# A change to a kernel

A Trainium2 kernel in raw Bass. Each change is traced through the code before it is run; then its result is given, and at the end why.

## The inputs

From the reference program:

~~~python
kernel_name = 'mk_perceiver_d1_seqx_r2_06c047'
~~~

The reference program's inputs, by name, type and shape:

~~~text
x: float32 [2, 128, 512]
ctx_1024: float32 [2, 2048, 512]
L0_xattn_Wq: float32 [512, 512]
L0_xattn_bq: float32 [512]
L0_xattn_Wk: float32 [512, 512]
L0_xattn_bk: float32 [512]
L0_xattn_Wv: float32 [512, 512]
L0_xattn_bv: float32 [512]
L0_xattn_Wo: float32 [512, 512]
L0_xattn_bo: float32 [512]
L0_attn_wq: float32 [512, 512]
L0_attn_bq: float32 [512]
L0_attn_wk: float32 [512, 512]
L0_attn_bk: float32 [512]
L0_attn_wv: float32 [512, 512]
L0_attn_bv: float32 [512]
L0_attn_wo: float32 [512, 512]
L0_attn_bo: float32 [512]
L0_attn_gamma: float32 [512]
L0_attn_beta: float32 [512]
L0_ffn_W_router: float32 [512, 4]
L0_ffn_W1: float32 [4, 512, 2048]
L0_ffn_b1: float32 [4, 2048]
L0_ffn_Wo: float32 [2048, 512]
L0_ffn_bo: float32 [512]
L0_ffn_ln_gamma: float32 [512]
L0_ffn_ln_beta: float32 [512]
~~~

## The kernel

This version passes the check below.

~~~python
from contextlib import ExitStack
import concourse.bass as bass
from concourse import mybir
F32 = mybir.dt.float32
F32R = mybir.dt.float32r
ALU = mybir.AluOpType
ACT = mybir.ActivationFunctionType
AX = mybir.AxisListType
P = 128
KB = 1024
EPS = 1e-5
EPS_FFN = 1e-12
def perceiver_block(nc, a, out):
    B, T, D = a["x"].shape
    S = a["ctxT"].shape[0] // B * a["ctxT"].shape[3]
    H = 16
    DH = D // H
    KT = D // P
    HPG = P // DH
    G = H // HPG
    CH = a["ctxT"].shape[3]
    C = S // CH
    JT = CH // P
    NKT = S // P
    TOK = B * T
    E = a["W_router"].shape[2]
    I = a["W1"].shape[2]
    IT = I // P
    IC = I // CH
    NW1 = E * KT
    SCALE = float(DH) ** -0.5
    NH2 = B * H
    TPH = T // H
    G2 = NH2 // HPG
    assert G == JT and T == P and TPH * H == P and KT == G and IC * B == 8
    with ExitStack() as ctx:
        base = -(-nc.sbuf_base // 32) * 32
        ctx.enter_context(nc.sbuf_tensor("arena", [P, (207 * KB) // 4], F32))
        def at(name, shape, dtype, kb):
            return nc.alloc_sbuf_tensor_at(name, shape, dtype, offset=base + int(kb * KB))
        def sem(name):
            return ctx.enter_context(nc.semaphore(name))
        wkH = at("wkH", [P, KT, D], F32R, 0)
        wkL = at("wkL", [P, KT, D], F32R, 8)
        wvH = at("wvH", [P, KT, D], F32R, 16)
        wvL = at("wvL", [P, KT, D], F32R, 24)
        raw = at("raw", [P, KT, CH], F32, 32)
        ctxH = [at(f"ctxH{i}", [P, KT, CH], F32R, 40 + 8 * i) for i in range(2)]
        ctxL = [at(f"ctxL{i}", [P, KT, CH], F32R, 56 + 8 * i) for i in range(2)]
        PT = at("PT", [P, HPG, NKT, T], F32, 40)
        kH = at("kH", [P, G, S], F32R, 72)
        kL = at("kL", [P, G, S], F32R, 104)
        V = at("V", [P, NKT, D], F32, 136)
        Pm = [at(f"Pm{i}", [P, S], F32, kb) for i, kb in enumerate((168, 32))]
        qmH = at("qmH", [P, G, HPG, T], F32R, 176)
        qmL = at("qmL", [P, G, HPG, T], F32R, 184)
        x = at("x_sb", [P, B, D], F32, 192)
        qT = at("qT", [P, G, TOK], F32, 196)
        attnT = at("attnT", [P, G, TOK], F32, 200)
        ident = at("ident", [P, P], F32, 204)
        RT = at("RT", [P, T], F32, 204.5)
        rexp = at("rexp", [P, HPG, DH], F32, 205)
        small = at("small", [P, 384], F32, 205.5)
        wq = at("wq", [P, KT, D], F32, 136)
        wk_raw = at("wk_raw", [P, KT, D], F32, 144)
        wv_raw = at("wv_raw", [P, KT, D], F32, 152)
        xn = at("xn", [P, B, D], F32, 160)
        xnT = at("xnT", [P, KT, TOK], F32, 164)
        wo = at("wo", [P, KT, D], F32, 0)
        wq2 = at("wq2", [P, KT, D], F32, 8)
        wk2 = at("wk2", [P, KT, D], F32, 16)
        wv2 = at("wv2", [P, KT, D], F32, 24)
        wo2 = at("wo2", [P, KT, D], F32, 32)
        woF = at("woF", [P, IT, D], F32, 0)
        qkvn = at("qkvn", [P, B, 3, D], F32, 40)
        yT = at("yT", [P, KT, TOK], F32, 52)
        y = at("y", [P, B, D], F32, 56)
        cn = at("cn", [P, B, D], F32, 60)
        cT = at("cT", [P, KT, TOK], F32, 64)
        u = at("u", [P, B, D], F32, 68)
        yTH = at("yTH", [P, KT, TOK], F32R, 40)
        yTL = at("yTL", [P, KT, TOK], F32R, 44)
        resid = at("resid", [P, B, D], F32, 60)
        hidT = at("hidT", [P, IT, TOK], F32, 40)
        w1raw = [at(f"w1raw{i}", [P, I], F32, 72 + 8 * i) for i in range(2)]
        w1H = [at(f"w1H{i}", [P, I], F32R, 88 + 16 * i) for i in range(2)]
        w1L = [at(f"w1L{i}", [P, I], F32R, 96 + 16 * i) for i in range(2)]
        P2 = at("P2", [P, NH2, P], F32, 104)
        rows = at("rows", [P, 8, D], F32, 120)
        KM = at("KM", [P, G2, HPG, P], F32, 136)
        PT2 = at("PT2", [P, NH2, P], F32, 152)
        qkvp = at("qkvp", [P, B, 3, H, DH], F32, 168)
        c2 = [at(f"c2_{b}", [P, H, DH], F32, 168 + 6 * b) for b in range(B)]
        V2 = at("V2", [P, NH2, DH + 1], F32, 180)
        QT2 = at("QT2", [P, G2, P], F32, 185)
        zH = at("zH", [P, NW1, TOK], F32R, 136)
        zL = at("zL", [P, NW1, TOK], F32R, 152)
        b1raw = at("b1raw", [E, I], F32, 8)
        b1H = at("b1H", [E, I], F32R, 168)
        b1L = at("b1L", [E, I], F32R, 176)
        mask = at("mask", [P, E, TOK], F32, 185)
        ohT = at("ohT", [E, B, P], F32R, 189.5)
        wr = at("wr", [P, KT, E], F32, 191)
        hid = at("hid", [P, B, I], F32, 168)
        rowsA = at("rowsA", [P, 2, D], F32, 196)
        x2 = at("x2", [P, B, D], F32, 200)
        col = [0]
        def cols(n):
            col[0] += n
            assert col[0] <= 384
            return small[:, col[0] - n:col[0]]
        NLN = 5 * B
        stats = cols(NLN * 6).rearrange("p (n s) -> p n s", n=NLN)
        meanvar = cols(NLN * 2).rearrange("p (n s) -> p n s", n=NLN)
        vareps = cols(NLN)
        rstd = cols(NLN)
        minus_half = cols(1)
        bqs = cols(G)
        bias3 = cols(3 * G).rearrange("p (k g) -> p k g", k=3)
        mx = cols(2 * C).rearrange("p (k c) -> p k c", k=2)
        nmax = cols(2)
        den = cols(H * C).rearrange("p (h c) -> p h c", h=H)
        dsum = cols(HPG)
        recip = cols(HPG)
        mx2 = cols(NH2)
        recip2 = cols(NH2)
        logit = cols(B * E).rearrange("p (b e) -> p b e", b=B)
        lmax = cols(B)
        order = cols(E)
        rank = cols(B * E).rearrange("p (b e) -> p b e", b=B)
        rmax = cols(B)
        onehot = cols(B * E).rearrange("p (b e) -> p b e", b=B)
        ps = ctx.enter_context(nc.psum_tensor("ps", [P, 8, CH], F32))
        SB = 4
        PT_BANKS = (4, 5, 6)
        PT_ACT, PT_DVE = (0, 2), (1, 3)
        PV_BANK = 7
        QKV_BANKS = (4, 5, 6, 7, 0, 1)
        QK2_BANKS = (2, 0)
        CT_BANKS = (2, 0)
        x_in, wq_in, wk_in, wv_in, bias_in = (sem(n) for n in ("x_in", "wq_in", "wk_in", "wv_in", "bias_in"))
        raw_in = sem("raw_in")
        wo_in, wqkv2_in, wo2_in, rowsA_in, rows_in, w1_in0, w1_in1, woF_in, wr_in, b1_in = (
            sem(n) for n in ("wo_in", "wqkv2_in", "wo2_in", "rowsA_in", "rows_in", "w1_in0", "w1_in1", "woF_in", "wr_in", "b1_in"))
        w1_in = [w1_in0, w1_in1]
        ident_done, zero_done, half_done = sem("ident_done"), sem("zero_done"), sem("half_done")
        var_done, rstd_done, norm_done = sem("var_done"), sem("rstd_done"), sem("norm_done")
        xT_mm, xT_done, q_mm = sem("xT_mm"), sem("xT_done"), sem("q_mm")
        wk_split, wv_hi, wv_split, bq_scaled = sem("wk_split"), sem("wv_hi"), sem("wv_split"), sem("bq_scaled")
        ctx_hi, ctx_split = sem("ctx_hi"), sem("ctx_split")
        k_mm, k_hi, k_lo = sem("k_mm"), sem("k_hi"), sem("k_lo")
        v_mm = sem("v_mm")
        v_done = sem("v_done")
        qm_hi, qm_done = sem("qm_hi"), sem("qm_done")
        s_mm, max_part, max_done = sem("s_mm"), sem("max_part"), sem("max_done")
        exp_done, t_mm = sem("exp_done"), sem("t_mm")
        pt_act, pt_dve = sem("pt_act"), sem("pt_dve")
        pv_mm, rexp_done, r_mm, r_copied, o_done = (
            sem(n) for n in ("pv_mm", "rexp_done", "r_mm", "r_copied", "o_done"))
        dve_step = sem("dve_step")
        wo_mm, yT_mm, yT_done, qkv_mm, qkv_ready = (sem(n) for n in ("wo_mm", "yT_mm", "yT_done", "qkv_mm", "qkv_ready"))
        c2_ready, ones_ready, v2_ready, q2T_mm, k2T_mm = (sem(n) for n in ("c2_ready", "ones_ready", "v2_ready", "q2T_mm", "k2T_mm"))
        qt2_ready, km_zero, km_ready, s2_mm, sub2_done = (sem(n) for n in ("qt2_ready", "km_zero", "km_ready", "s2_mm", "sub2_done"))
        exp2_done, p2T_mm, pt2_act, pt2_dve, pv2_mm = (sem(n) for n in ("exp2_done", "p2T_mm", "pt2_act", "pt2_dve", "pv2_mm"))
        cT_mm, cT_done, o2_mm, x2T_mm, x2T_done = (sem(n) for n in ("cT_mm", "cT_done", "o2_mm", "x2T_mm", "x2T_done"))
        logit_mm, z_ready, ohT_mm, ohT_ready, zT_mm = (sem(n) for n in ("logit_mm", "z_ready", "ohT_mm", "ohT_ready", "zT_mm"))
        z_hi, z_split, w1_hi, w1_split, b1_hi = (sem(n) for n in ("z_hi", "z_split", "w1_hi", "w1_split", "b1_hi"))
        b1_split, w1_tile, w1_mm, gelu_done, hT_mm = (sem(n) for n in ("b1_split", "w1_tile", "w1_mm", "gelu_done", "hT_mm"))
        hT_act, hT_dve, f_mm, out_ready, stored = (sem(n) for n in ("hT_act", "hT_dve", "f_mm", "out_ready", "stored"))
        yT_hi, yT_lo, mask_mm, mask_done, resid_done = (
            sem(n) for n in ("yT_hi", "yT_lo", "mask_mm", "mask_done", "resid_done"))
        qkv_out, qkv_in = [sem(f"qkv_out{b}") for b in range(B)], [sem(f"qkv_in{b}") for b in range(B)]
        c2_out, c2_in = [sem(f"c2_out{b}") for b in range(B)], [sem(f"c2_in{b}") for b in range(B)]
        qkv_dram = nc.dram_tensor("qkv_dram", [B, 3, T, D], F32, kind="Internal").ap()
        c_dram = nc.dram_tensor("c_dram", [B, T, D], F32, kind="Internal").ap()
        qkv_by_token = [qkv_dram[b].rearrange("k t n -> t k n") for b in range(B)]
        qkv_by_position = [qkv_dram[b].rearrange("k (h t) (c d) -> (t c) k h d", t=TPH, d=DH) for b in range(B)]
        c_by_position = [c_dram[b].rearrange("(h t) (c d) -> (t c) h d", t=TPH, d=DH) for b in range(B)]
        block = ctx.enter_context(nc.Block())
        @block.sync
        def _(sp):
            sp.dma_start(x[:], a["x"].rearrange("b t d -> t b d")).then_inc(x_in, 16)
            sp.dma_start(bias3, a["bias3"]).then_inc(bias_in, 16)
            sp.dma_start(wk_raw[:], a["xWk"]).then_inc(wk_in, 16)
            sp.dma_start(wq[:], a["xWq"]).then_inc(wq_in, 16)
            sp.dma_start(raw[:], a["ctxT"][0]).then_inc(raw_in, 16)
            sp.dma_start(wv_raw[:], a["xWv"]).then_inc(wv_in, 16)
            for b in range(B):
                if b:
                    sp.wait_ge(t_mm, b * (H * C))
                    sp.dma_start(raw[:], a["ctxT"][b * C]).then_inc(raw_in, 16)
                with sp.Fori(b * C + 1, (b + 1) * C) as k:
                    sp.wait_ge(ctx_split, k)
                    sp.dma_start(raw[:], a["ctxT"][bass.ds(k, 1)].rearrange("a p k s -> (a p) k s")).then_inc(raw_in, 16)
            sp.wait_ge(v_mm, B * C * JT)
            sp.wait_ge(ctx_split, B * C)
            for t, n, s in ((wo, "xWo", wo_in), (wq2, "wq", wqkv2_in), (wk2, "wk", wqkv2_in),
                            (wv2, "wv", wqkv2_in)):
                sp.dma_start(t[:], a[n]).then_inc(s, 16)
            sp.wait_ge(qm_done, B * HPG)
            for n in range(2):
                sp.dma_start(rowsA[:, n, :], a["rows"][n:n + 1, :].to_broadcast([P, D])).then_inc(rowsA_in, 16)
            sp.wait_ge(s_mm, B * H * C)
            sp.dma_start(wr[:], a["W_router"]).then_inc(wr_in, 16)
            for n in range(8):
                sp.dma_start(rows[:, n, :], a["rows"][2 + n:3 + n, :].to_broadcast([P, D])).then_inc(rows_in, 16)
            w1_v = a["W1"].rearrange("e (k p) i -> (e k) p i", p=P)
            for n in range(2):
                sp.dma_start(w1raw[n][:], w1_v[n]).then_inc(w1_in[n], 16)
            sp.wait_ge(t_mm, B * H * C)
            sp.dma_start(wo2[:], a["wo"]).then_inc(wo2_in, 16)
            for b in range(B):
                sp.wait_ge(qkv_ready, 3 * (b + 1))
                sp.dma_start(qkv_by_token[b], qkvn[:, b, :, :]).then_inc(qkv_out[b], 16)
                sp.wait_ge(qkv_out[b], 16)
                sp.dma_start(qkvp[:, b, :, :, :], qkv_by_position[b]).then_inc(qkv_in[b], 16)
            sp.dma_start(b1raw[:], a["b1"]).then_inc(b1_in, 16)
            for b in range(B):
                sp.wait_ge(c2_ready, b + 1)
                sp.dma_start(c_by_position[b], c2[b][:]).then_inc(c2_out[b], 16)
                sp.wait_ge(c2_out[b], 16)
                sp.dma_start(cn[:, b, :], c_dram[b]).then_inc(c2_in[b], 16)
            for n in range(2, NW1):
                sp.wait_ge(w1_split, n - 1)
                sp.dma_start(w1raw[n % 2][:], w1_v[n]).then_inc(w1_in[n % 2], 16)
                if n == 3:
                    sp.wait_ge(o2_mm, B)
                    sp.wait_ge(b1_split, 2)
                    sp.dma_start(woF[:], a["ffn_Wo"]).then_inc(woF_in, 16)
            for b in range(B):
                sp.wait_ge(out_ready, b + 1)
                sp.dma_start(out[b], u[:, b, :]).then_inc(stored, 16)
            sp.wait_ge(stored, 16 * B)
        @block.gpsimd
        def _(pool):
            pool.memset(ident[:], 0.0).then_inc(ident_done, 1)
            pool.memset(minus_half, -0.5).then_inc(half_done, 1)
            pool.memset(qmH[:].bitcast(F32), 0.0).then_inc(zero_done, 1)
            pool.memset(qmL[:].bitcast(F32), 0.0).then_inc(zero_done, 1)
            for e in range(E):
                pool.memset(order[:, e:e + 1], float(E - e)).then_inc(half_done, 1)
            pool.wait_ge(ident_done, 1)
            pool.affine_select(out=ident[:], in_=ident[:], compare_op=ALU.not_equal, fill=1.0, base=0,
                               pattern=[[-1, P]], channel_multiplier=1).then_inc(ident_done, 1)
            def rsqrt(n):
                pool.wait_ge(half_done, 1 + E)
                pool.wait_ge(var_done, n + 1)
                pool.tensor_tensor(rstd[:, n:n + 1], vareps[:, n:n + 1], minus_half, ALU.pow).then_inc(rstd_done, 1)
            for b in range(B):
                rsqrt(b)
            pool.wait_ge(wv_hi, 1)
            pool.tensor_tensor(wvL[:], wv_raw[:], wvH[:].bitcast(F32), ALU.subtract).then_inc(wv_split, 1)
            pool.wait_ge(zero_done, 2)
            pool.wait_ge(wv_split, 1)
            pool.wait_ge(v_done, G)
            for b in range(B):
                if b:
                    pool.wait_ge(s_mm, b * (H * C))
                for i in range(HPG):
                    q = slice(DH * i, DH * (i + 1))
                    if b or i:
                        pool.wait_ge(qm_done, b * HPG + i)
                    pool.tensor_copy(qmH[q, :, i, :], qT[q, :, b * T:(b + 1) * T]).then_inc(qm_hi, 1)
                    pool.wait_ge(qm_hi, b * HPG + i + 1)
                    pool.tensor_tensor(qmL[q, :, i, :], qT[q, :, b * T:(b + 1) * T],
                                       qmH[q, :, i, :].bitcast(F32), ALU.subtract).then_inc(qm_done, 1)
            pool.wait_ge(qm_done, B * HPG)
            pool.wait_ge(pv_mm, B * G)
            pool.memset(KM[:], 0.0).then_inc(km_zero, 1)
            pool.wait_ge(km_zero, 1)
            for n in range(B, NLN):
                rsqrt(n)
        @block.scalar
        def _(act):
            for b in range(B):
                act.wait_ge(xT_mm, b + 1)
                act.copy(xnT[:, :, b * T:(b + 1) * T],
                         ps[:, b, :].rearrange("p (k t) -> p k t", k=KT)).then_inc(xT_done, 1)
            act.wait_ge(wv_in, 16)
            act.copy(wvH[:], wv_raw[:]).then_inc(wv_hi, 1)
            act.wait_ge(bq_scaled, 1)
            for m in range(G):
                act.wait_ge(q_mm, m + 1)
                act.activation(qT[:, m, :], ps[:, 4 + m, 0:TOK], ACT.Identity, bias=bqs[:, m:m + 1],
                               scale=SCALE).then_inc(v_done, 1)
            with act.Fori(0, B) as b:
                with act.Fori(0, C) as c:
                    for m in range(G):
                        act.wait_ge(k_mm, b * (C * G) + c * G + (m + 1))
                        act.activation(kH[:, m, bass.ds(c * CH, CH)], ps[:, m, :], ACT.Identity,
                                       bias=bias3[:, 1, m:m + 1]).then_inc(k_hi, 1)
                    for j in range(JT):
                        act.wait_ge(v_mm, b * (C * JT) + c * JT + (j + 1))
                        act.copy(V[:, bass.ds(c * JT + j, 1), :].rearrange("p a n -> p (a n)"), ps[:, 4 + j, :]).then_inc(v_done, 1)
                def pt_copy(h, c):
                    g, i = divmod(h, HPG)
                    act.wait_ge(t_mm, b * (H * C) + (C * h + c + 1))
                    if g == 0:
                        act.wait_ge(v_mm, (b + 1) * (C * JT))
                    else:
                        act.wait_ge(pv_mm, b * G + g)
                    act.copy(PT[:, i, c * JT:(c + 1) * JT, :].rearrange("p k t -> p (k t)"),
                             ps[:, PT_BANKS[(C * h + c) % len(PT_BANKS)], :]).then_inc(pt_act, 1)
                for h in range(H):
                    if h > 1 and h % HPG == 1:
                        act.wait_ge(r_mm, b * G + h // HPG)
                        act.copy(RT[:], ps[:, PV_BANK, P:2 * P]).then_inc(r_copied, 1)
                    for c in range(C):
                        if h and c in PT_ACT:
                            pt_copy(h - 1, c)
                        if h > 1:
                            act.wait_ge(t_mm, b * (H * C) + (C * (h - 2) + c + 1))
                        act.wait_ge(max_done, b * H + (h + 1))
                        act.activation(Pm[h % 2][:, c * CH:(c + 1) * CH], ps[:, (C * h + c) % SB, :], ACT.Exp,
                                       bias=nmax[:, h % 2:h % 2 + 1], accum_out=den[:, h, c:c + 1]).then_inc(exp_done, 1)
                for c in PT_ACT:
                    pt_copy(H - 1, c)
                act.wait_ge(r_mm, (b + 1) * G)
                act.copy(RT[:], ps[:, PV_BANK, P:2 * P]).then_inc(r_copied, 1)
                act.wait_ge(s_mm, (b + 1) * (H * C))
                act.wait_ge(pv_mm, (b + 1) * G)
                act.wait_ge(t_mm, (b + 1) * (H * C))
            def transposed(dst, sem_in, b, bank, sem_out):
                act.wait_ge(sem_in, b + 1)
                act.copy(dst[:, :, b * T:(b + 1) * T],
                         ps[:, bank, :].rearrange("p (k t) -> p k t", k=KT)).then_inc(sem_out, 1)
            for b in range(B):
                transposed(yT, yT_mm, b, 2 + b, yT_done)
            def queries2(b):
                act.wait_ge(q2T_mm, b + 1)
                act.copy(QT2[:, G * b:G * (b + 1), :].rearrange("p g t -> p (g t)"), ps[:, QK2_BANKS[b], :])\
                   .then_inc(qt2_ready, 1)
            queries2(0)
            for n in range(G2 + 3):
                if n == 2:
                    queries2(1)
                if n < G2:
                    act.wait_ge(sub2_done, n + 1)
                    act.activation(P2[:, HPG * n:HPG * (n + 1), :], P2[:, HPG * n:HPG * (n + 1), :],
                                   ACT.Exp, scale=SCALE).then_inc(exp2_done, 1)
                g = n - 3
                if g >= 0 and g % 2 == 0:
                    act.wait_ge(p2T_mm, g + 1)
                    act.copy(PT2[:, HPG * g:HPG * (g + 1), :].rearrange("p h t -> p (h t)"),
                             ps[:, 4 + g % 4, :]).then_inc(pt2_act, 1)
            for b in range(B):
                transposed(cT, cT_mm, b, CT_BANKS[b], cT_done)
            for b in range(B):
                transposed(yT, x2T_mm, b, 2 + b, x2T_done)
                transposed(yTH, x2T_mm, b, 2 + b, yT_hi)
            for n in range(E // 2):
                act.wait_ge(mask_mm, n + 1)
                act.copy(mask[:, 2 * n:2 * n + 2, :].rearrange("p e t -> p (e t)"), ps[:, 4 + n, :])\
                   .then_inc(mask_done, 1)
            for b in range(B):
                for c in range(IC):
                    act.wait_ge(w1_mm, IC * b + c + 1)
                    act.activation(hid[:, b, c * CH:(c + 1) * CH], ps[:, IC * b + c, :], ACT.Gelu)\
                       .then_inc(gelu_done, 1)
            for n in range(0, IT // 2, 2):
                act.wait_ge(hT_mm, n + 1)
                act.copy(hidT[:, 2 * n:2 * n + 2, :].rearrange("p k t -> p (k t)"), ps[:, n % 4, :])\
                   .then_inc(hT_act, 1)
        @block.vector
        def _(dve):
            steps = [0]
            def step(ins):
                steps[0] += 1
                ins.then_inc(dve_step, 1)
                dve.wait_ge(dve_step, steps[0])
            def statistics(src, eps, n):
                step(dve.bn_stats(stats[:, n, :], src))
                step(dve.bn_aggr(meanvar[:, n, :], stats[:, n, :]))
                dve.tensor_scalar(vareps[:, n:n + 1], meanvar[:, n, 1:2], eps, None, ALU.add).then_inc(var_done, 1)
            def normalize(src, dst, n):
                dve.wait_ge(rstd_done, n + 1)
                dve.tensor_scalar(dst, src, meanvar[:, n, 0:1], rstd[:, n:n + 1],
                                  ALU.subtract, ALU.mult).then_inc(norm_done, 1)
            dve.wait_ge(x_in, 16)
            for b in range(B):
                statistics(x[:, b, :], EPS, b)
            for b in range(B):
                normalize(x[:, b, :], xn[:, b, :], b)
            dve.wait_ge(wk_in, 16)
            step(dve.tensor_copy(wkH[:], wk_raw[:]))
            dve.tensor_tensor(wkL[:], wk_raw[:], wkH[:].bitcast(F32), ALU.subtract).then_inc(wk_split, 1)
            dve.wait_ge(bias_in, 16)
            dve.tensor_scalar(bqs, bias3[:, 0, :], SCALE, None, ALU.mult).then_inc(bq_scaled, 1)
            with dve.Fori(0, B) as b:
                def split(c):
                    dve.wait_ge(raw_in, b * (16 * C) + 16 * (c + 1))
                    if c >= 2:
                        dve.wait_ge(v_mm, b * (C * JT) + JT * (c - 1))
                    dve.tensor_copy(ctxH[c % 2][:], raw[:]).then_inc(ctx_hi, 1)
                    dve.wait_ge(ctx_hi, b * C + (c + 1))
                    dve.tensor_tensor(ctxL[c % 2][:], raw[:], ctxH[c % 2][:].bitcast(F32),
                                      ALU.subtract).then_inc(ctx_split, 1)
                split(0)
                for c in range(C):
                    if c + 1 < C:
                        split(c + 1)
                    for m in range(G):
                        dve.wait_ge(k_hi, b * (C * G) + (c * G + m + 1))
                        dve.scalar_tensor_tensor(out=kL[:, m, c * CH:(c + 1) * CH], in0=ps[:, m, :],
                                                 scalar=bias3[:, 1, m:m + 1],
                                                 in1=kH[:, m, c * CH:(c + 1) * CH].bitcast(F32),
                                                 op0=ALU.add, op1=ALU.subtract).then_inc(k_lo, 1)
                def maxima(h):
                    for c in range(C):
                        dve.wait_ge(s_mm, b * (H * C) + (C * h + c + 1))
                        dve.tensor_reduce(mx[:, h % 2, c:c + 1], ps[:, (C * h + c) % SB, :], AX.X, ALU.max).then_inc(max_part, 1)
                    dve.wait_ge(max_part, b * (H * C) + C * (h + 1))
                    dve.tensor_reduce(nmax[:, h % 2:h % 2 + 1], mx[:, h % 2, :], AX.X, ALU.max,
                                      negate=True).then_inc(max_done, 1)
                def pt_copies(h):
                    g, i = divmod(h, HPG)
                    for c in PT_DVE:
                        dve.wait_ge(t_mm, b * (H * C) + (C * h + c + 1))
                        if g == 0:
                            dve.wait_ge(v_mm, (b + 1) * (C * JT))
                        else:
                            dve.wait_ge(pv_mm, b * G + g)
                        dve.tensor_copy(PT[:, i, c * JT:(c + 1) * JT, :].rearrange("p k t -> p (k t)"),
                                        ps[:, PT_BANKS[(C * h + c) % len(PT_BANKS)], :]).then_inc(pt_dve, 1)
                def reciprocals(g):
                    dve.wait_ge(exp_done, b * (H * C) + C * HPG * (g + 1))
                    dve.tensor_reduce(dsum, den[:, HPG * g:HPG * (g + 1), :], AX.X, ALU.add).then_inc(rexp_done, 1)
                    dve.wait_ge(rexp_done, b * (3 * G) + (3 * g + 1))
                    dve.reciprocal(recip, dsum).then_inc(rexp_done, 1)
                    dve.wait_ge(rexp_done, b * (3 * G) + (3 * g + 2))
                    if g:
                        dve.wait_ge(r_mm, b * G + g)
                    dve.tensor_copy(rexp[:], recip.rearrange("p (h o) -> p h o", o=1).to_broadcast([P, HPG, DH]))\
                       .then_inc(rexp_done, 1)
                def outputs(g):
                    dve.wait_ge(r_copied, b * G + (g + 1))
                    dve.wait_ge(pv_mm, b * G + (g + 1))
                    dst = attnT[:, g, bass.ds(b * T, T)]
                    dve.tensor_tensor(dst, ps[:, PV_BANK, 0:T], RT[:], ALU.mult).then_inc(o_done, 1)
                    dve.wait_ge(o_done, b * (2 * G) + (2 * g + 1))
                    dve.tensor_scalar(dst, dst, bias3[:, 2, g:g + 1], None, ALU.add).then_inc(o_done, 1)
                for h in range(H):
                    maxima(h)
                    if h and h % HPG == 0:
                        reciprocals(h // HPG - 1)
                    if h:
                        pt_copies(h - 1)
                    if h > 1 and h % HPG == 1:
                        outputs(h // HPG - 1)
                reciprocals(G - 1)
                pt_copies(H - 1)
                outputs(G - 1)
                dve.wait_ge(pv_mm, (b + 1) * G)
                dve.wait_ge(r_mm, (b + 1) * G)
            names = ("bk", "bv", "bo", "beta", "gamma", "fbo", "fbeta", "fgamma")
            row = {n: rows[:, k, :] for k, n in enumerate(names)} | {"xbo": rowsA[:, 0, :], "bq": rowsA[:, 1, :]}
            dve.wait_ge(rowsA_in, 32)
            for b in range(B):
                step(dve.tensor_tensor(x[:, b, :], x[:, b, :], row["xbo"], ALU.add))
            for b in range(B):
                dve.wait_ge(wo_mm, b + 1)
                step(dve.tensor_tensor(x[:, b, :], ps[:, b, :], x[:, b, :], ALU.add))
                statistics(x[:, b, :], EPS, B + b)
                normalize(x[:, b, :], y[:, b, :], B + b)
            dve.wait_ge(rows_in, 8 * 16)
            for b in range(B):
                for k, bias in enumerate(("bq", "bk", "bv")):
                    dve.wait_ge(qkv_mm, 3 * b + k + 1)
                    dve.tensor_tensor(qkvn[:, b, k, :], ps[:, QKV_BANKS[3 * b + k], :], row[bias], ALU.add)\
                       .then_inc(qkv_ready, 1)
            dve.wait_ge(norm_done, 2 * B)
            for b in range(B):
                step(dve.tensor_tensor(u[:, b, :], y[:, b, :], row["bo"], ALU.add))
                step(dve.tensor_tensor(x[:, b, :], x[:, b, :], row["beta"], ALU.add))
            dve.memset(V2[:, :, DH:DH + 1], 1.0).then_inc(v2_ready, 1)
            def keys_and_values(b):
                dve.wait_ge(km_zero, 1)
                dve.wait_ge(k2T_mm, b + 1)
                kps = ps[:, QK2_BANKS[b] + 1, :].rearrange("p (g t) -> p g t", t=P)
                for i in range(HPG):
                    q = slice(DH * i, DH * (i + 1))
                    dve.tensor_copy(KM[q, G * b:G * (b + 1), i, :], kps[q, :, :]).then_inc(km_ready, 1)
                dve.wait_ge(qkv_in[b], 16)
                dve.tensor_copy(V2[:, H * b:H * (b + 1), 0:DH], qkvp[:, b, 2, :, :]).then_inc(v2_ready, 1)
            keys_and_values(0)
            for n in range(G2 + 3):
                if n == 2:
                    keys_and_values(1)
                if n < G2:
                    bank = ps[:, 4 + n % 4, :].rearrange("p (h t) -> p h t", h=HPG)
                    m = mx2[:, HPG * n:HPG * (n + 1)]
                    dve.wait_ge(s2_mm, n + 1)
                    step(dve.tensor_reduce(m, bank, AX.X, ALU.max))
                    dve.tensor_tensor(P2[:, HPG * n:HPG * (n + 1), :], bank,
                                      m.rearrange("p (h o) -> p h o", o=1).to_broadcast([P, HPG, P]),
                                      ALU.subtract).then_inc(sub2_done, 1)
                g = n - 3
                if g >= 0 and g % 2:
                    dve.wait_ge(p2T_mm, g + 1)
                    dve.tensor_copy(PT2[:, HPG * g:HPG * (g + 1), :].rearrange("p h t -> p (h t)"),
                                    ps[:, 4 + g % 4, :]).then_inc(pt2_dve, 1)
            for b in range(B):
                dve.wait_ge(pv2_mm, b + 1)
                o2 = ps[:, QK2_BANKS[b]:QK2_BANKS[b] + 2, 0:8 * (DH + 1)].rearrange("p a (h d) -> p a h d", h=8)
                r = recip2[:, H * b:H * (b + 1)].rearrange("p (a h o) -> p a h o", a=2, o=1)
                step(dve.reciprocal(r, o2[:, :, :, DH:DH + 1]))
                dve.tensor_tensor(c2[b][:].rearrange("p (a h) d -> p a h d", a=2), o2[:, :, :, 0:DH],
                                  r.to_broadcast([P, 2, 8, DH]), ALU.mult).then_inc(c2_ready, 1)
            def split_w1(n):
                dve.wait_ge(w1_in[n % 2], 16 * (n // 2 + 1))
                if n >= 2:
                    dve.wait_ge(w1_tile, n - 1)
                dve.tensor_copy(w1H[n % 2][:], w1raw[n % 2][:]).then_inc(w1_hi, 1)
                dve.wait_ge(w1_hi, n + 1)
                dve.tensor_tensor(w1L[n % 2][:], w1raw[n % 2][:], w1H[n % 2][:].bitcast(F32),
                                  ALU.subtract).then_inc(w1_split, 1)
            split_w1(0)
            for b in range(B):
                ub = u[:, b, :]
                dve.wait_ge(o2_mm, b + 1)
                step(dve.tensor_tensor(ub, ps[:, 4 + b, :], ub, ALU.add))
                statistics(ub, EPS, 2 * B + 2 * b)
                normalize(ub, ub, 2 * B + 2 * b)
                dve.wait_ge(norm_done, 2 * B + 2 * b + 1)
                step(dve.tensor_tensor(ub, ub, row["gamma"], ALU.mult))
                step(dve.tensor_tensor(x2[:, b, :], x[:, b, :], ub, ALU.add))
                statistics(x2[:, b, :], EPS, 2 * B + 2 * b + 1)
                normalize(x2[:, b, :], y[:, b, :], 2 * B + 2 * b + 1)
            dve.wait_ge(half_done, 1 + E)
            for b in range(B):
                dve.wait_ge(logit_mm, b + 1)
                step(dve.tensor_copy(logit[:, b, :], ps[:, 6 + b, 0:E]))
            wide = lambda t: t.rearrange("p (b o) -> p b o", o=1).to_broadcast([P, B, E])
            step(dve.tensor_reduce(lmax, logit, AX.X, ALU.max))
            step(dve.tensor_tensor(rank, logit, wide(lmax), ALU.is_ge))
            step(dve.tensor_tensor(rank, rank, order.rearrange("p (o e) -> p o e", o=1).to_broadcast([P, B, E]),
                                   ALU.mult))
            step(dve.tensor_reduce(rmax, rank, AX.X, ALU.max))
            dve.tensor_tensor(onehot, rank, wide(rmax), ALU.is_equal).then_inc(z_ready, 1)
            for b in range(B):
                t = slice(b * T, (b + 1) * T)
                dve.wait_ge(yT_hi, b + 1)
                dve.tensor_tensor(yTL[:, :, t], ps[:, 2 + b, :].rearrange("p (k t) -> p k t", k=KT),
                                  yTH[:, :, t].bitcast(F32), ALU.subtract).then_inc(yT_lo, 1)
            dve.wait_ge(b1_in, 16)
            dve.tensor_copy(b1H[:], b1raw[:]).then_inc(b1_split, 1)
            dve.wait_ge(b1_split, 1)
            dve.tensor_tensor(b1L[:], b1raw[:], b1H[:].bitcast(F32), ALU.subtract).then_inc(b1_split, 1)
            dve.wait_ge(ohT_mm, 1)
            dve.tensor_copy(ohT[:], ps[0:E, 1, 0:TOK].rearrange("p (b t) -> p b t", b=B)).then_inc(ohT_ready, 1)
            def masked_tokens(e):
                m = mask[:, e:e + 1, :].to_broadcast([P, KT, TOK])
                for z, t in ((zH, yTH), (zL, yTL)):
                    dve.tensor_tensor(z[:, KT * e:KT * (e + 1), :], t[:].bitcast(F32), m, ALU.mult)\
                       .then_inc(z_split, 1)
            dve.wait_ge(mask_done, E // 2)
            dve.wait_ge(yT_lo, B)
            masked_tokens(0)
            for n in range(1, NW1):
                split_w1(n)
                if n % KT == 1 and n // KT + 1 < E:
                    masked_tokens(n // KT + 1)
                if n == KT:
                    dve.wait_ge(norm_done, 4 * B)
                    for b in range(B):
                        step(dve.tensor_tensor(resid[:, b, :], y[:, b, :], row["fbo"], ALU.add))
                        step(dve.tensor_tensor(x2[:, b, :], x2[:, b, :], row["fbeta"], ALU.add))
            for n in range(1, IT // 2, 2):
                dve.wait_ge(hT_mm, n + 1)
                dve.tensor_copy(hidT[:, 2 * n:2 * n + 2, :].rearrange("p k t -> p (k t)"), ps[:, n % 4, :])\
                   .then_inc(hT_dve, 1)
            for b in range(B):
                ub = u[:, b, :]
                dve.wait_ge(f_mm, b + 1)
                step(dve.tensor_tensor(ub, ps[:, 4 + b, :], resid[:, b, :], ALU.add))
                statistics(ub, EPS_FFN, 4 * B + b)
                normalize(ub, ub, 4 * B + b)
                dve.wait_ge(norm_done, 4 * B + b + 1)
                step(dve.tensor_tensor(ub, ub, row["fgamma"], ALU.mult))
                dve.tensor_tensor(ub, x2[:, b, :], ub, ALU.add).then_inc(out_ready, 1)
        @block.tensor
        def _(pe):
            def transposes(src, b, bank, sem_out):
                for k in range(KT):
                    last = pe.transpose(ps[:, bank, k * T:(k + 1) * T], src[:, b, k * P:(k + 1) * P], ident[:])
                last.then_inc(sem_out, 1)
            def product(dst, pairs):
                for n, (l, r) in enumerate(pairs):
                    mm = pe.matmul(dst, l, r, start=(n == 0), stop=(n == len(pairs) - 1))
                return mm
            pe.wait_ge(ident_done, 2)
            for b in range(B):
                pe.wait_ge(norm_done, b + 1)
                transposes(xn, b, b, xT_mm)
            pe.wait_ge(xT_done, B)
            pe.wait_ge(wq_in, 16)
            for m in range(G):
                product(ps[:, 4 + m, 0:TOK], [(wq[:, k, m * P:(m + 1) * P], xnT[:, k, :]) for k in range(KT)])\
                    .then_inc(q_mm, 1)
            pe.wait_ge(wk_split, 1)
            pe.wait_ge(v_done, G)
            with pe.Fori(0, B) as b:
                with pe.Fori(0, C // 2) as cc:
                    for half in range(2):
                        cH, cL = ctxH[half], ctxL[half]
                        pe.wait_ge(ctx_split, b * C + cc * 2 + (half + 1))
                        for m in range(G):
                            f = slice(m * P, (m + 1) * P)
                            product(ps[:, m, :], [(w[:, k, f], c[:, k, :]) for k in range(KT)
                                                  for w, c in ((wkH, cH), (wkL, cH), (wkH, cL))]).then_inc(k_mm, 1)
                        pe.wait_ge(wv_split, 1)
                        pe.wait_ge(v_done, b * (C * JT) + cc * (2 * JT) + (half + 1) * JT)
                        for j in range(JT):
                            t = slice(j * P, (j + 1) * P)
                            product(ps[:, 4 + j, :], [(c[:, k, t], w[:, k, :]) for k in range(KT)
                                                      for c, w in ((cH, wvH), (cH, wvL), (cL, wvH))]).then_inc(v_mm, 1)
                        pe.wait_ge(k_lo, b * (C * G) + cc * (2 * G) + (half + 1) * G)
                pe.wait_ge(qm_done, (b + 1) * HPG)
                pe.wait_ge(v_done, (b + 1) * (C * JT) + JT)
                def scores(h):
                    g, i = divmod(h, HPG)
                    for c in range(C):
                        t = C * h + c
                        if t >= SB:
                            pe.wait_ge(exp_done, b * (H * C) + (t - SB + 1))
                        kk = slice(c * CH, (c + 1) * CH)
                        product(ps[:, t % SB, :], [(qmH[:, g, i, :], kH[:, g, kk]), (qmH[:, g, i, :], kL[:, g, kk]),
                                              (qmL[:, g, i, :], kH[:, g, kk])]).then_inc(s_mm, 1)
                def transpose_probs(h):
                    for c in range(C):
                        t = C * h + c
                        pe.wait_ge(exp_done, b * (H * C) + (t + 1))
                        if t >= len(PT_BANKS):
                            h0, c0 = divmod(t - len(PT_BANKS), C)
                            done, by = (pt_act, PT_ACT) if c0 in PT_ACT else (pt_dve, PT_DVE)
                            pe.wait_ge(done, b * (H * len(by)) + (h0 * len(by) + by.index(c0) + 1))
                        for j in range(JT):
                            last = pe.transpose(ps[:, PT_BANKS[t % len(PT_BANKS)], j * P:(j + 1) * P],
                                                Pm[h % 2][:, c * CH + j * P:c * CH + (j + 1) * P], ident[:])
                        last.then_inc(t_mm, 1)
                def weighted_values(g):
                    pe.wait_ge(pt_act, b * (H * len(PT_ACT)) + HPG * len(PT_ACT) * (g + 1))
                    pe.wait_ge(pt_dve, b * (H * len(PT_DVE)) + HPG * len(PT_DVE) * (g + 1))
                    if g:
                        pe.wait_ge(o_done, b * (2 * G) + 2 * g)
                    for n in range(NKT):
                        for i in range(HPG):
                            q = slice(DH * i, DH * (i + 1))
                            last = pe.matmul(ps[q, PV_BANK, 0:T], V[:, n, (HPG * g + i) * DH:(HPG * g + i + 1) * DH],
                                             PT[:, i, n, :], start=(n == 0), stop=(n == NKT - 1))
                    last.then_inc(pv_mm, 1)
                    pe.wait_ge(rexp_done, b * (3 * G) + 3 * (g + 1))
                    pe.matmul(ps[:, PV_BANK, P:2 * P], rexp[:].rearrange("p h d -> p (h d)"), ident[:],
                              start=True, stop=True).then_inc(r_mm, 1)
                for h in range(H):
                    scores(h)
                    if h > 1 and h % HPG == 1:
                        weighted_values(h // HPG - 1)
                    if h:
                        transpose_probs(h - 1)
                transpose_probs(H - 1)
                weighted_values(G - 1)
                pe.wait_ge(exp_done, (b + 1) * (H * C))
                pe.wait_ge(o_done, (b + 1) * (2 * G))
            pe.wait_ge(wo_in, 16)
            pe.wait_ge(o_done, B * 2 * G)
            pe.wait_ge(exp_done, B * H * C)
            for b in range(B):
                product(ps[:, b, :], [(attnT[:, k, b * T:(b + 1) * T], wo[:, k, :]) for k in range(KT)])\
                    .then_inc(wo_mm, 1)
            pe.wait_ge(wqkv2_in, 48)
            for b in range(B):
                pe.wait_ge(norm_done, B + b + 1)
                transposes(y, b, 2 + b, yT_mm)
            for b in range(B):
                pe.wait_ge(yT_done, b + 1)
                for k, w in enumerate((wq2, wk2, wv2)):
                    product(ps[:, QKV_BANKS[3 * b + k], :],
                            [(yT[:, kt, b * T:(b + 1) * T], w[:, kt, :]) for kt in range(KT)]).then_inc(qkv_mm, 1)
            def transpose_qk(b):
                pe.wait_ge(qkv_in[b], 16)
                for k, sem_out in enumerate((q2T_mm, k2T_mm)):
                    for g in range(G):
                        last = pe.transpose(ps[:, QK2_BANKS[b] + k, g * P:(g + 1) * P],
                                            qkvp[:, b, k, HPG * g:HPG * (g + 1), :].rearrange("p h d -> p (h d)"),
                                            ident[:])
                    last.then_inc(sem_out, 1)
            def outputs2(b):
                for h in range(H):
                    n = (h % 8) * (DH + 1)
                    last = pe.matmul(ps[:, QK2_BANKS[b] + h // 8, n:n + DH + 1], PT2[:, H * b + h, :],
                                     V2[:, H * b + h, :], start=True, stop=True)
                last.then_inc(pv2_mm, 1)
            pe.wait_ge(qkv_ready, 3 * B)
            transpose_qk(0)
            for g in range(G2 + 3):
                if g == 2:
                    transpose_qk(1)
                if g < G2:
                    if g % G == 0:
                        pe.wait_ge(qt2_ready, g // G + 1)
                        pe.wait_ge(km_ready, HPG * (g // G + 1))
                    if g >= 4:
                        pe.wait_ge(pt2_dve if g % 2 else pt2_act, (g - 4) // 2 + 1)
                    pe.matmul(ps[:, 4 + g % 4, :], QT2[:, g, :], KM[:, g, :, :].rearrange("p h t -> p (h t)"),
                              start=True, stop=True).then_inc(s2_mm, 1)
                if g >= 3:
                    pe.wait_ge(exp2_done, g - 3 + 1)
                    for i in range(HPG):
                        last = pe.transpose(ps[:, 4 + (g - 3) % 4, i * P:(i + 1) * P],
                                            P2[:, HPG * (g - 3) + i, :], ident[:])
                    last.then_inc(p2T_mm, 1)
                if g == G2:
                    pe.wait_ge(pt2_act, G // 2)
                    pe.wait_ge(pt2_dve, G // 2)
                    pe.wait_ge(v2_ready, 2)
                    outputs2(0)
            pe.wait_ge(pt2_act, G2 // 2)
            pe.wait_ge(pt2_dve, G2 // 2)
            pe.wait_ge(v2_ready, 3)
            outputs2(1)
            for b in range(B):
                pe.wait_ge(c2_ready, b + 1)
                pe.wait_ge(c2_in[b], 16)
                transposes(cn, b, CT_BANKS[b], cT_mm)
                pe.wait_ge(cT_done, b + 1)
                pe.wait_ge(wo2_in, 16)
                product(ps[:, 4 + b, :], [(cT[:, k, b * T:(b + 1) * T], wo2[:, k, :]) for k in range(KT)])\
                    .then_inc(o2_mm, 1)
            pe.wait_ge(wr_in, 16)
            for b in range(B):
                pe.wait_ge(norm_done, 2 * B + 2 * (b + 1))
                transposes(y, b, 2 + b, x2T_mm)
                pe.wait_ge(x2T_done, b + 1)
                product(ps[:, 6 + b, 0:E], [(yT[:, k, b * T:(b + 1) * T], wr[:, k, :]) for k in range(KT)])\
                    .then_inc(logit_mm, 1)
            pe.wait_ge(z_ready, 1)
            for e in range(E):
                for b in range(B):
                    last = pe.matmul(ps[:, 4 + e // 2, (e % 2) * TOK + b * T:(e % 2) * TOK + (b + 1) * T],
                                     onehot[:, b, e:e + 1].to_broadcast([P, P]), ident[:], start=True, stop=True)
                if e % 2:
                    last.then_inc(mask_mm, 1)
            for b in range(B):
                last = pe.transpose(ps[0:E, 1, b * T:(b + 1) * T], onehot[:, b, :], ident[:])
            last.then_inc(ohT_mm, 1)
            pe.wait_ge(ohT_ready, 1)
            pe.wait_ge(b1_split, 2)
            pe.wait_ge(mask_done, E // 2)
            pe.wait_ge(yT_lo, B)
            for b in range(B):
                for c in range(IC):
                    for n, part in enumerate((b1H, b1L)):
                        pe.matmul(ps[:, IC * b + c, :], ohT[:, b, :], part[:, c * CH:(c + 1) * CH],
                                  start=(n == 0), stop=False)
            for n in range(NW1):
                pe.wait_ge(z_split, 2 * (n // KT + 1))
                pe.wait_ge(w1_split, n + 1)
                wH, wL = w1H[n % 2], w1L[n % 2]
                for b in range(B):
                    t = slice(b * T, (b + 1) * T)
                    for c in range(IC):
                        cc = slice(c * CH, (c + 1) * CH)
                        dst = ps[:, IC * b + c, :]
                        pe.matmul(dst, zH[:, n, t], wH[:, cc], start=False, stop=False)
                        pe.matmul(dst, zH[:, n, t], wL[:, cc], start=False, stop=False)
                        last = pe.matmul(dst, zL[:, n, t], wH[:, cc], start=False, stop=(n == NW1 - 1))
                        if n == NW1 - 1:
                            last.then_inc(w1_mm, 1)
                if n < NW1 - 1:
                    last.then_inc(w1_tile, 1)
            for n in range(IT // 2):
                pe.wait_ge(gelu_done, IC + n // 2 + 1)
                if n >= 4:
                    pe.wait_ge(hT_dve if n % 2 else hT_act, (n - 4) // 2 + 1)
                for k in range(2):
                    for b in range(B):
                        last = pe.transpose(ps[:, n % 4, (B * k + b) * T:(B * k + b + 1) * T],
                                            hid[:, b, (2 * n + k) * P:(2 * n + k + 1) * P], ident[:])
                last.then_inc(hT_mm, 1)
            pe.wait_ge(gelu_done, B * IC)
            pe.wait_ge(hT_act, IT // 4)
            pe.wait_ge(hT_dve, IT // 4)
            pe.wait_ge(woF_in, 16)
            for b in range(B):
                product(ps[:, 4 + b, :], [(hidT[:, k, b * T:(b + 1) * T], woF[:, k, :]) for k in range(IT)])\
                    .then_inc(f_mm, 1)
ROWS = ("L0_xattn_bo", "L0_attn_bq", "L0_attn_bk", "L0_attn_bv", "L0_attn_bo", "L0_attn_beta", "L0_attn_gamma",
        "L0_ffn_bo", "L0_ffn_ln_beta", "L0_ffn_ln_gamma")
def kernel(**inputs):
    import numpy as np
    import concourse.bacc as bacc
    from concourse.bass_utils import run_bass_kernel_spmd
    v = {n: np.asarray(t) for n, t in inputs.items()}
    B, T, D = v["x"].shape
    CH = 512
    def tiles(w):
        return w.reshape(-1, P, w.shape[-1]).transpose(1, 0, 2)
    laid = {
        "x": v["x"],
        "ctxT": v["ctx_1024"].reshape(-1, CH, D // P, P).transpose(0, 3, 2, 1),
        "xWq": tiles(v["L0_xattn_Wq"]), "xWk": tiles(v["L0_xattn_Wk"]), "xWv": tiles(v["L0_xattn_Wv"]),
        "xWo": tiles(v["L0_xattn_Wo"]),
        "bias3": np.stack([v["L0_xattn_" + n].reshape(D // P, P).T for n in ("bq", "bk", "bv")], 1),
        "wq": tiles(v["L0_attn_wq"]), "wk": tiles(v["L0_attn_wk"]), "wv": tiles(v["L0_attn_wv"]),
        "wo": tiles(v["L0_attn_wo"]),
        "rows": np.stack([v[n] for n in ROWS]),
        "W_router": tiles(v["L0_ffn_W_router"]), "W1": v["L0_ffn_W1"], "b1": v["L0_ffn_b1"],
        "ffn_Wo": tiles(v["L0_ffn_Wo"]),
    }
    nc = bacc.Bacc("TRN2", target_bir_lowering=False, num_devices=1)
    arrays, aps = {}, {}
    for name, t in laid.items():
        t = np.ascontiguousarray(t)
        arrays["in_" + name] = t
        aps[name] = nc.dram_tensor("in_" + name, t.shape, mybir.dt.from_np(t.dtype), kind="ExternalInput").ap()
    out = nc.dram_tensor("out_dram", (B, T, D), F32, kind="ExternalOutput").ap()
    perceiver_block(nc, aps, out)
    r = run_bass_kernel_spmd(nc, [arrays], core_ids=[0])
    return r.results[0]["out_dram"]
~~~

## The check

Each version is built for the chip and then run in the instruction-level simulator with its race detector on. The run must end, and the outputs must be finite and agree with the reference within bounds. A version can fail by a data race, a semaphore race, a deadlock, NaN or inf, wrong values, a read of memory that it has not written, or a refusal by the build. The simulator fills memory that was never written with NaN and refuses most reads of bytes that still belong to an earlier tile. The race detector takes semaphore waits and drains, with what follows from them, as order. Queue order serves between TensorE's matmuls and transposes, except in the row-tile case below; on another engine it does not order a compute instruction's write after an earlier compute instruction's read, whatever the distance. It also counts as data races, when nothing orders them, two engines on one PSUM bank and 32-partition quadrant, reads included; two matmuls from different row tiles of one tiling mode into one bank and quadrant; and two Pool instructions in which different Q7 cores both read or both write the same 16 partitions, the cores being counted from each operand's start partition. A wait on an engine's compute instruction covers its earlier compute instructions. Most reads of SBUF or PSUM bytes last written under another tensor's name are refused, padding included.

## Change 1, to the kernel above

~~~diff
--- before.py
+++ after.py
@@ -617,27 +617,25 @@
                         pe.wait_ge(k_lo, b * (C * G) + cc * (2 * G) + (half + 1) * G)
                 pe.wait_ge(qm_done, (b + 1) * HPG)
                 pe.wait_ge(v_done, (b + 1) * (C * JT) + JT)
-                def scores(h):
+                def score(h, c):
                     g, i = divmod(h, HPG)
-                    for c in range(C):
-                        t = C * h + c
-                        if t >= SB:
-                            pe.wait_ge(exp_done, b * (H * C) + (t - SB + 1))
-                        kk = slice(c * CH, (c + 1) * CH)
-                        product(ps[:, t % SB, :], [(qmH[:, g, i, :], kH[:, g, kk]), (qmH[:, g, i, :], kL[:, g, kk]),
-                                              (qmL[:, g, i, :], kH[:, g, kk])]).then_inc(s_mm, 1)
-                def transpose_probs(h):
-                    for c in range(C):
-                        t = C * h + c
-                        pe.wait_ge(exp_done, b * (H * C) + (t + 1))
-                        if t >= len(PT_BANKS):
-                            h0, c0 = divmod(t - len(PT_BANKS), C)
-                            done, by = (pt_act, PT_ACT) if c0 in PT_ACT else (pt_dve, PT_DVE)
-                            pe.wait_ge(done, b * (H * len(by)) + (h0 * len(by) + by.index(c0) + 1))
-                        for j in range(JT):
-                            last = pe.transpose(ps[:, PT_BANKS[t % len(PT_BANKS)], j * P:(j + 1) * P],
-                                                Pm[h % 2][:, c * CH + j * P:c * CH + (j + 1) * P], ident[:])
-                        last.then_inc(t_mm, 1)
+                    t = C * h + c
+                    if t >= SB:
+                        pe.wait_ge(exp_done, b * (H * C) + (t - SB + 1))
+                    kk = slice(c * CH, (c + 1) * CH)
+                    product(ps[:, t % SB, :], [(qmH[:, g, i, :], kH[:, g, kk]), (qmH[:, g, i, :], kL[:, g, kk]),
+                                          (qmL[:, g, i, :], kH[:, g, kk])]).then_inc(s_mm, 1)
+                def transpose_probs(h, c):
+                    t = C * h + c
+                    pe.wait_ge(exp_done, b * (H * C) + (t + 1))
+                    if t >= len(PT_BANKS):
+                        h0, c0 = divmod(t - len(PT_BANKS), C)
+                        done, by = (pt_act, PT_ACT) if c0 in PT_ACT else (pt_dve, PT_DVE)
+                        pe.wait_ge(done, b * (H * len(by)) + (h0 * len(by) + by.index(c0) + 1))
+                    for j in range(JT):
+                        last = pe.transpose(ps[:, PT_BANKS[t % len(PT_BANKS)], j * P:(j + 1) * P],
+                                            Pm[h % 2][:, c * CH + j * P:c * CH + (j + 1) * P], ident[:])
+                    last.then_inc(t_mm, 1)
                 def weighted_values(g):
                     pe.wait_ge(pt_act, b * (H * len(PT_ACT)) + HPG * len(PT_ACT) * (g + 1))
                     pe.wait_ge(pt_dve, b * (H * len(PT_DVE)) + HPG * len(PT_DVE) * (g + 1))
@@ -653,12 +651,14 @@
                     pe.matmul(ps[:, PV_BANK, P:2 * P], rexp[:].rearrange("p h d -> p (h d)"), ident[:],
                               start=True, stop=True).then_inc(r_mm, 1)
                 for h in range(H):
-                    scores(h)
                     if h > 1 and h % HPG == 1:
                         weighted_values(h // HPG - 1)
-                    if h:
-                        transpose_probs(h - 1)
-                transpose_probs(H - 1)
+                    for c in range(C):
+                        score(h, c)
+                        if h:
+                            transpose_probs(h - 1, c)
+                for c in range(C):
+                    transpose_probs(H - 1, c)
                 weighted_values(G - 1)
                 pe.wait_ge(exp_done, (b + 1) * (H * C))
                 pe.wait_ge(o_done, (b + 1) * (2 * G))
~~~

### Trace

**Step 1. The diff in order.**
- Hunk 1a: `scores(h)` becomes `score(h, c)`. It writes PSUM bank `t % SB` (banks 0 to 3), waits on `exp_done` and increments `s_mm`. The per-tile body is the same text.
- Hunk 1b: `transpose_probs(h)` becomes `transpose_probs(h, c)`. It writes banks 4, 5, 6, reads `Pm[h % 2]`, waits on `exp_done`, `pt_act` or `pt_dve`, and increments `t_mm`.
- Hunk 2: in the head loop `weighted_values(h // HPG - 1)` moves ahead of the scores of head h. Scores and transposes alternate by chunk, and head 15's transposes run in a final loop over c.

Constants: from B = 2, H = 16 and bank width 512, the four transposes in one bank and `G == JT` give JT = 4, G = 4, HPG = 4, DH = 32, D = 512. `PT_ACT` (0, 2) and `PT_DVE` (1, 3) give C = 4. No new operand, buffer or semaphore appears.

**Step 2. Names and counts.** The printed code calls the old helpers only in this head loop and right after it, and all those calls are rewritten. `s_mm` still rises once per t = 0..63 in ascending order. `t_mm` does too: heads 0 to 14 inside the loop, then `transpose_probs(H - 1, c)` for c = 0..3, which makes 64. Each count therefore still names the same tile. No wait was dropped with a removed line.

**Step 3. First trips.** At h = 0, `score(0, 0..3)` has t = 0..3, below SB, so there is no exp wait. `maxima(0)` gets `s_mm` 1..4 and ACT runs exp(0, 0..3). At h = 1:
- c = 0: `score(1, 0)` has t = 4 and waits `exp_done` 1. `transpose_probs(0, 0)` also waits 1, then writes bank 4.
- c = 1 and c = 2 wait `exp_done` 2 and 3, using banks 5 and 6.
- c = 3: `score(1, 3)` waits 4. `transpose_probs(0, 3)` has t = 3, so t-3 = 0, h0 = 0, c0 = 0, `pt_act` 1.

Can ACT supply that copy? Its h = 1 trip starts with `pt_copy(0, 0)`, before `act.wait_ge(max_done, ...)`. It needs `t_mm` 1, already produced at c = 0, and `v_mm` for the whole batch, produced before the head loop. No cycle arises.

**Step 4. Does interleaving make `score(h, 3)` wait on something that itself needs head h's maximum?** This is the new dependence: `score(h, 3)` now sits behind `transpose_probs(h - 1, 0..2)` in the PE queue. Their waits for general h:
- chunk 0: t-3 is (h-2, 1), a `pt_dve` copy.
- chunk 1: t-3 is (h-2, 2), a `pt_act` copy.
- chunk 2: t-3 is (h-2, 3), a `pt_dve` copy.

DVE performs `pt_copies(h - 2)` in its trip h-1, after `maxima(h - 1)`, whose scores were issued in PE trip h-1. ACT performs `pt_copy(h - 2, 2)` in its trip h-1 before exp(h-1, 2), after waits on `max_done` of head h-1 only. None of the three needs `max_done` of head h. The chunk 3 transpose needs `pt_copy(h - 1, 0)`, which opens ACT trip h before its max wait. So the only head-h ACT work demanded lies in front of the maximum.

**Step 5. h = 4, the group end.** PE alternates score(4, c), t = 16..19, with waits 13..16, and transpose(3, c). ACT copies (3, 0) on `t_mm` 13, which gives `pt_act` 7; exps (4, 0) and (4, 1) follow after `max_done` 5; `pt_copy(3, 2)` gives `pt_act` 8. DVE runs `maxima(4)`, then `reciprocals(0)` with `exp_done` 16, which belongs to head 3, then `pt_copies(3)`, giving `pt_dve` 8. `rexp_done` stands at 3.

**Step 6. h = 5, moved `weighted_values(0)`.** It waits `pt_act` 8, `pt_dve` 8 and, before the `rexp` matmul, `rexp_done` 3. Do any of these require scores of head 5, now behind it? Step 5 shows all three come from trip 4 of ACT and DVE, and those need at most `s_mm` 20 and `t_mm` 16, both issued by PE in trip 4. The call can finish.

ACT trip 5 begins with `act.wait_ge(r_mm, b * G + h // HPG)`, value 1, and copies RT. It is served before score(5, 0). `pt_copy(4, 0)` waits `pv_mm` 1, and the transpose for it follows `weighted_values(0)` in the PE queue. DVE trip 5 runs `maxima(5)`, then `pt_copies(4)`, then `outputs(0)`, which waits `r_copied` 1 and `pv_mm` 1. All are reachable.

**Step 7. Later groups and the end.** At h = 9, `weighted_values(1)` waits `o_done` 2, raised by `outputs(0)` in DVE trip 5. DVE trip 8's `reciprocals(1)` waits `r_mm` 1, raised in PE trip 5. At h = 13 the values are `o_done` 4 and `pt_act` 24. After the loop, transpose(15, 3) has t = 63, t-3 = 60, `pt_act` 31: ACT's tail loop copies (15, 0) right after trip 15. DVE's tail runs `reciprocals(3)` with `exp_done` 64 and `r_mm` 3, then `pt_copies(15)`. `weighted_values(3)` waits `pt_act` 32, `pt_dve` 32 and `o_done` 6, and `outputs(2)` ran in DVE trip 13. This ends cleanly.

**Step 8. Memory reuse under the new order.**
- Score bank: score(h, c) overwrites bank c after exp(h-1, c), and that exp waited on `max_done`, so both ACT's and DVE's reads are finished.
- Transpose banks: each rewrite waits for the copy three tiles earlier, by count. PE's concurrent writes in banks 0 to 3 do not meet these.
- `Pm[h % 2]`: exp(h, c) still waits `t_mm` for (h-2, c) explicitly, so it does not lean on the scores coming later.
- `nmax[h % 2]` is rewritten after `s_mm` of (h, 3), which follows exp(h-1, 3), hence all exps of head h-2.
- `PT`: group g ≥ 1 copies wait `pv_mm` g, while the PV matmuls wait for all 16 copies of their group.
- Bank 7: PE's next write waits `o_done` 2g. `outputs` waits `r_copied`, so ACT's and DVE's reads do not overlap.
- `rexp` is rewritten only after `r_mm`; `RT` is recopied after `r_mm` g+1, itself behind `o_done` 2g.

**Step 9. Accumulation state.** Could a `start` in an interleaved transpose clear a score group's bits? The Trainium skill's PSUM page says the clear covers the bank and the quadrants written. Each three-matmul score group finishes before the transpose, which lies in another bank. The PV quadrants and the later `rexp` matmul in bank 7 keep their order.

**Step 10. Second batch and readers outside.** `ps[:, m, :]` is rewritten after `exp_done` 64 and banks 4 to 7 after `weighted_values(3)` and `o_done` 8. SP's reload of `raw` over `Pm[1]` waits `t_mm` 64, still the last transpose of the batch. The pool's rewrite of `qmH` waits `s_mm` 64, still every score. The DMAs of `wr`, `rows` and `w1raw` over `qmL`, `kL` and `kH` wait `s_mm` 128, with the same meaning.

**Step 11. Weighing.** The riskiest new order is `weighted_values` ahead of head h's scores, closed by DVE trip h-1 running `reciprocals` and `pt_copies(h - 1)` before the next `maxima`. The second is score(h, 3) behind three transposes, closed by step 4: none of the three copies they wait for needs `max_done` of head h. No fault was found; the forecast is a pass.

Verdict before the run: it passes the check (chance of passing: 95 in 100).

### Result

The version passed the check. It also gave the right result on a Trainium2 chip.

## Why change 1 passed

A near version deadlocked:

~~~text
DeadlockException: Deadlock detected!
simulate(): machine quiescent with 15 timeline(s) still parked — deadlock:
  Core 0: PE waits for ACT, ACT waits for PE.
  The program has branches, so an instruction said to be still to come may never run.
  Core 0: PE is stuck at I-2442 (Matmult, kernel.py:636): pt_act (Sem143) is 8 and must be >= 9. ACT I-453 (TensorCopy, kernel.py:302) adds 1 on each pass of its loop, and ACT is stuck in that loop at I-558; 31 more instructions would add to it.
[cut]
~~~

From that version to this one:

~~~diff
--- before.py
+++ after.py
@@ -652,10 +652,10 @@
                               start=True, stop=True).then_inc(r_mm, 1)
                 for h in range(H):
+                    if h > 1 and h % HPG == 1:
+                        weighted_values(h // HPG - 1)
                     for c in range(C):
                         score(h, c)
                         if h:
                             transpose_probs(h - 1, c)
-                    if h > 1 and h % HPG == 1:
-                        weighted_values(h // HPG - 1)
                 for c in range(C):
                     transpose_probs(H - 1, c)
~~~

The order is tightest at h = 5, where bank 4 + (19 % 3) = 5 must be free for `transpose_probs(4, 3)`. There t = 19 and t - 3 = 16, so the tile is (4, 0) and the wait is `pt_act` 4·2 + 0 + 1 = 9. ACT supplies that copy in its trip 5, but `act.wait_ge(r_mm, b * G + h // HPG)` stands in front of it, and `pt_copy(4, 0)` itself waits `pv_mm` 1. Both counts come only from `weighted_values(0)`.

The passing version issues `weighted_values(h // HPG - 1)` before the chunk loop. Its own waits, `pt_act` 8, `pt_dve` 8 and `rexp_done` 3, are met by ACT and DVE trip 4, so it asks nothing of head 5.

The near version calls it after the loop. Its message reads `pt_act (Sem143) is 8 and must be >= 9`, exactly the wait of `transpose_probs(4, 3)`. ACT's I-558 is likely the `r_mm` wait; the message does not name its semaphore. PE waits for the copy, and ACT waits for a matmul queued behind PE's wait.

The deciding rule comes from the code: a queue's blocking wait must not need anything that only a later instruction of that queue produces. The original kernel was protected because it also called `weighted_values` before `transpose_probs(h - 1)`.

The trace in hindsight. The forecast was right. Step 6 decided it: it shows that the moved call needs only trip 4, and that ACT trip 5 starts with the `r_mm` wait and then the `pv_mm` wait of `pt_copy(4, 0)`. It leaves unsaid that `transpose_probs(4, 3)` needs `pt_act` 9 from that copy; step 4 holds that link in general form.

Step 4 is false in "which opens ACT trip h before its max wait": at h = 5, 9 and 13 the `r_mm` wait and the RT copy come first. Step 6 states the order correctly for trip 5. Step 11 misnames a call: with h the head of the moved `weighted_values`, DVE trip h-1 runs `pt_copies(h - 2)`, not `pt_copies(h - 1)`; step 5 has it right for h = 5, with `pt_copies(3)` in trip 4. The other numbers recount correctly.

No step rested on left-out lines. The pass confirms the moved `weighted_values` and the interleaved bank reuse under the checker; the chip run gave the right result.

To carry over. When per-head PE work is interleaved by chunk, follow each bank-free wait through the whole prefix of the engine trip that supplies it, group-boundary waits such as `r_mm` and `pv_mm` included, and check that PE issues their producers earlier in its own queue.
